# Expert gate and up projections rebuilt on split float32r operands, with the expert pipeline reordered across TensorE, VectorE, ScalarE and SP, plus a small reorder of the attention-phase VectorE work

A Trainium2 kernel in raw Bass, reviewed for correctness before it was run.

## The reference

~~~python
import numpy as np
import jax
import jax.numpy as jnp
def _softmax(x, axis=-1):
    return jax.nn.softmax(x, axis=axis)
def _gelu(x):
    return jax.nn.gelu(x, approximate=True)
def _silu(x):
    return jax.nn.silu(x)
def _sigmoid(x):
    return jax.nn.sigmoid(x)
def _layernorm(x, axis=-1, eps=1e-05):
    m = jnp.mean(x, axis=axis, keepdims=True)
    v = jnp.var(x, axis=axis, keepdims=True)
    return (x - m) / jnp.sqrt(v + eps)
def _scatter_add(tgt, idx, src, axis=0):
    return tgt.at[idx].add(src)
def _segment_sum(src, seg, n):
    return jax.ops.segment_sum(src, seg, n)
kernel_name = 'mk_seq_preln_d1_jaxref_r8_7ce3b1'
def setup_inputs(seed: int=0):
    np.random.seed(seed)
    _w = jnp.asarray
    def _L0_attn_setup():
        import jax, jax.numpy as jnp
        import numpy as np
        B, T, D, H = (4, 256, 128, 16)
        HEAD_DIM = D // H
        LOCAL_WINDOW = 64
        def _rotate_half(t):
            t1, t2 = jnp.split(t, 2, axis=-1)
            return jnp.concatenate([-t2, t1], axis=-1)
        def _apply_rope(q, k):
            Tq, d = (q.shape[2], q.shape[3])
            half = d // 2
            theta = 1.0 / 10000.0 ** (jnp.arange(half, dtype=jnp.float32) / half)
            pos = jnp.arange(Tq, dtype=jnp.float32)
            freqs = pos[:, None] * theta[None, :]
            freqs = jnp.concatenate([freqs, freqs], axis=-1)
            cos = jnp.cos(freqs)[None, None]
            sin = jnp.sin(freqs)[None, None]
            q = q * cos + _rotate_half(q) * sin
            k = k * cos + _rotate_half(k) * sin
            return (q, k)
        key = jax.random.key(seed)
        k1, k2, k3 = jax.random.split(key, 3)
        x = jax.random.normal(k1, (B, T, D), dtype=jnp.float32)
        Wqkv = jax.random.normal(k2, (D, 3 * D), dtype=jnp.float32) * 0.02
        Wout = jax.random.normal(k3, (D, D), dtype=jnp.float32) * 0.02
        return {'x': x, 'Wqkv': Wqkv, 'Wout': Wout}
    _L0_attn_in = _L0_attn_setup()
    def _L0_ffn_setup():
        import jax, jax.numpy as jnp
        import numpy as np
        B, S, D = (2, 256, 128)
        E, G, K = (32, 8, 4)
        H, SH = (256, 256)
        CAP_FACTOR = 1.25
        def _l2norm(v):
            n = jnp.linalg.norm(v, axis=-1, keepdims=True)
            return v / jnp.maximum(n, 1e-12)
        key = jax.random.key(seed)
        ks = jax.random.split(key, 10)
        x = jax.random.normal(ks[0], (B, S, D), jnp.float32)
        group_centroids = jax.random.normal(ks[1], (G, D), jnp.float32) * 0.02
        expert_centroids = jax.random.normal(ks[2], (E, D), jnp.float32) * 0.02
        bias = jnp.zeros((E,), jnp.float32)
        sd_in = 1.0 / np.sqrt(D).astype(np.float32)
        sd_h = 1.0 / np.sqrt(H).astype(np.float32)
        wg = jax.random.normal(ks[3], (E, D, H), jnp.float32) * sd_in
        wu = jax.random.normal(ks[4], (E, D, H), jnp.float32) * sd_in
        wd = jax.random.normal(ks[5], (E, H, D), jnp.float32) * sd_h
        sg = jax.random.normal(ks[6], (D, SH), jnp.float32) * sd_in
        su = jax.random.normal(ks[7], (D, SH), jnp.float32) * sd_in
        sd_w = jax.random.normal(ks[8], (SH, D), jnp.float32) * sd_h
        return dict(x=x, group_centroids=group_centroids, expert_centroids=expert_centroids, bias=bias, wg=wg, wu=wu, wd=wd, sg=sg, su=su, sd=sd_w)
    _L0_ffn_in = _L0_ffn_setup()
    _d = {'L0_attn_x': _L0_attn_in['x'], 'L0_attn_Wqkv': _L0_attn_in['Wqkv'], 'L0_attn_Wout': _L0_attn_in['Wout'], 'L0_ffn_group_centroids': _L0_ffn_in['group_centroids'], 'L0_ffn_expert_centroids': _L0_ffn_in['expert_centroids'], 'L0_ffn_bias': _L0_ffn_in['bias'], 'L0_ffn_wg': _L0_ffn_in['wg'], 'L0_ffn_wu': _L0_ffn_in['wu'], 'L0_ffn_wd': _L0_ffn_in['wd'], 'L0_ffn_sg': _L0_ffn_in['sg'], 'L0_ffn_su': _L0_ffn_in['su'], 'L0_ffn_sd': _L0_ffn_in['sd']}
    _x0 = _d['L0_attn_x']
    _d['L0_attn_x'] = jax.random.normal(jax.random.fold_in(jax.random.key(seed), 1), (4, 1024, 128), dtype=_x0.dtype)
    del _x0
    return _d
def reference(L0_attn_x, L0_attn_Wqkv, L0_attn_Wout, L0_ffn_group_centroids, L0_ffn_expert_centroids, L0_ffn_bias, L0_ffn_wg, L0_ffn_wu, L0_ffn_wd, L0_ffn_sg, L0_ffn_su, L0_ffn_sd):
    def _L0_attn_ref(x, Wqkv, Wout):
        import jax, jax.numpy as jnp
        import numpy as np
        B, T, D, H = (4, 256, 128, 16)
        HEAD_DIM = D // H
        LOCAL_WINDOW = 64
        def _rotate_half(t):
            t1, t2 = jnp.split(t, 2, axis=-1)
            return jnp.concatenate([-t2, t1], axis=-1)
        def _apply_rope(q, k):
            Tq, d = (q.shape[2], q.shape[3])
            half = d // 2
            theta = 1.0 / 10000.0 ** (jnp.arange(half, dtype=jnp.float32) / half)
            pos = jnp.arange(Tq, dtype=jnp.float32)
            freqs = pos[:, None] * theta[None, :]
            freqs = jnp.concatenate([freqs, freqs], axis=-1)
            cos = jnp.cos(freqs)[None, None]
            sin = jnp.sin(freqs)[None, None]
            q = q * cos + _rotate_half(q) * sin
            k = k * cos + _rotate_half(k) * sin
            return (q, k)
        Bx, Tx, C = x.shape
        h, d, w = (H, HEAD_DIM, LOCAL_WINDOW)
        qkv = x @ Wqkv
        q, k, v = jnp.split(qkv, 3, axis=-1)
        q = q.reshape(Bx, Tx, h, d).transpose(0, 2, 1, 3)
        k = k.reshape(Bx, Tx, h, d).transpose(0, 2, 1, 3)
        v = v.reshape(Bx, Tx, h, d).transpose(0, 2, 1, 3)
        q, k = _apply_rope(q, k)
        idx = jnp.arange(Tx)
        dist = idx[None, :] - idx[:, None]
        allowed = (dist <= 0) & (dist >= -(w - 1))
        scores = jnp.einsum('bhqd,bhkd->bhqk', q, k) / jnp.sqrt(jnp.float32(d))
        scores = jnp.where(allowed[None, None], scores, -jnp.inf)
        weights = jax.nn.softmax(scores, axis=-1)
        out = jnp.einsum('bhqk,bhkd->bhqd', weights, v)
        out = out.transpose(0, 2, 1, 3).reshape(Bx, Tx, C)
        return out @ Wout
    def _L0_ffn_ref(x, group_centroids, expert_centroids, bias, wg, wu, wd, sg, su, sd):
        import jax, jax.numpy as jnp
        import numpy as np
        B, S, D = (2, 256, 128)
        E, G, K = (32, 8, 4)
        H, SH = (256, 256)
        CAP_FACTOR = 1.25
        def _l2norm(v):
            n = jnp.linalg.norm(v, axis=-1, keepdims=True)
            return v / jnp.maximum(n, 1e-12)
        b, s, d = x.shape
        xf = x.reshape(-1, d)
        N = xf.shape[0]
        shared = jax.nn.silu(xf @ sg) * (xf @ su) @ sd
        xn = _l2norm(xf)
        group_scores = xn @ _l2norm(group_centroids).T
        n_top_groups = max(1, G // 2)
        _, top_group_idx = jax.lax.top_k(group_scores, n_top_groups)
        expert_scores = xn @ _l2norm(expert_centroids).T + bias
        expert_to_group = jnp.arange(E) // (E // G)
        sel = jnp.zeros((N, G), xf.dtype).at[jnp.arange(N)[:, None], top_group_idx].set(1.0)
        group_mask = sel[:, expert_to_group]
        masked = expert_scores * group_mask + (1.0 - group_mask) * -1000000000.0
        top_scores, top_idx = jax.lax.top_k(masked, K)
        gates = jax.nn.softmax(top_scores, axis=-1)
        capacity = max(1, int(N / E * K * CAP_FACTOR))
        flat_e = top_idx.reshape(-1)
        flat_g = gates.reshape(-1)
        tok = jnp.repeat(jnp.arange(N), K)
        onehot = jax.nn.one_hot(flat_e, E, dtype=jnp.int32)
        pos = jnp.cumsum(onehot, axis=0)[jnp.arange(N * K), flat_e] - 1
        keep = pos < capacity
        e_s = jnp.where(keep, flat_e, E)
        p_s = jnp.where(keep, pos, 0)
        buf = jnp.zeros((E + 1, capacity, d), xf.dtype).at[e_s, p_s].set(xf[tok])[:E]
        h = jax.nn.silu(jnp.einsum('ecd,edh->ech', buf, wg)) * jnp.einsum('ecd,edh->ech', buf, wu)
        out_e = jnp.einsum('ech,ehd->ecd', h, wd)
        gathered = out_e[flat_e, jnp.minimum(pos, capacity - 1)]
        contrib = gathered * (flat_g * keep.astype(xf.dtype))[:, None]
        routed = jnp.zeros_like(xf).at[tok].add(contrib)
        return (shared + routed).reshape(b, s, d)
    x = L0_attn_x
    x = x + _L0_attn_ref(_layernorm(x, axis=-1), L0_attn_Wqkv, L0_attn_Wout)
    x = x + _L0_ffn_ref(_layernorm(x, axis=-1), L0_ffn_group_centroids, L0_ffn_expert_centroids, L0_ffn_bias, L0_ffn_wg, L0_ffn_wu, L0_ffn_wd, L0_ffn_sg, L0_ffn_su, L0_ffn_sd)
    return x
_drawn_inputs = setup_inputs
def setup_inputs(seed=0):
    import zlib
    import numpy as np
    out = dict(_drawn_inputs(seed))
    spreads = {'L0_ffn_bias': (0.0, 0.1)}
    factors = {}
    for name, (base, spread) in spreads.items():
        noise = np.random.default_rng([zlib.crc32(name.encode()), seed]).standard_normal(out[name].shape)
        drawn = base * np.exp(spread * noise) if base else spread * noise
        out[name] = jnp.asarray(drawn.astype(out[name].dtype))
    for name, factor in factors.items():
        out[name] = (out[name] * factor).astype(out[name].dtype)
    return out
~~~

## The kernel before

This version passed the check below.

Parts that the change does not touch are left out, as marked.

~~~python
from collections import namedtuple
from contextlib import ExitStack
import concourse.bass as bass
from concourse import mybir
F32 = mybir.dt.float32
F32R = mybir.dt.float32r
BF16 = mybir.dt.bfloat16
U32 = mybir.dt.uint32
ALU = mybir.AluOpType
ACT = mybir.ActivationFunctionType
AX = mybir.AxisListType
P = 128
H, DH, WIN = 16, 8, 64
HALF = DH // 2
STRIP = 64
NS = P // STRIP
NG = H // NS
Q_HI, Q_MID, Q_LO = slice(0, 7, 3), slice(1, 5, 3), slice(2, 3)
K_HI, K_MID, K_LO = slice(0, 3), slice(3, 5), slice(6, 7)
PEN_ROW = 7 * DH
NU = H // 4
NEG = -1e30
NE, NGR, TOPG, TOPK = 32, 8, 4, 4
EPG = NE // NGR
FF = 256
EPS = 1e-5
Tile = namedtuple("Tile", "n half b")
def tile_of(half, b):
    return Tile(2 * half + b, half, b)
def constants(N, T):
# ... lines 31 to 46 left out
    fields = {
# ... lines 48 to 56 left out
        "numbers": np.tile(np.arange(NE), (P, 1)),
# ... lines 58 to 64 left out
def block_kernel(nc, x, w_qkv, w_out, group_c, expert_c, bias, w_g, w_u, w_d, s_g, s_u, s_d, const, out, where, cap):
    BT, T, D = x.shape
    N = BT * T
    NT = N // P
    NSLOT = NE * cap
    ST = cap // P
    SPAN = P + WIN
    ROW = D + 1
    OOB = float(1 << 20)
    QK_SCALE = float(DH) ** -0.5
    CH = cap // 2
    SHARED_EARLY = N // 1024
# ... lines 77 to 79 left out
    slots_d = nc.dram_tensor("expert_slots", [NSLOT, ROW], F32, kind="Internal").ap()
    pairs_d = nc.dram_tensor("pair_results", [N * TOPK, D], F32, kind="Internal").ap()
    slots_v = slots_d.rearrange("(e p j) c -> e p (j c)", p=P, j=ST)
    pairs_v = pairs_d.rearrange("(t p k) d -> t p (k d)", p=P, k=TOPK)
    with ExitStack() as ctx:
        def sb(name, shape, dt=F32):
            return ctx.enter_context(nc.sbuf_tensor(name, shape, dt))
        def sem(name):
            return ctx.enter_context(nc.semaphore(name))
        bank = [ctx.enter_context(nc.psum_tensor(f"bank{i}", [P, 512], F32)) for i in range(8)]
# ... lines 90 to 157 left out
        exr = sb("exr", [P, 1])
        oh = sb("oh", [P, TOPK, NE])
        msel = sb("msel", [P, 2, NE], BF16)
        macc = sb("macc", [P, 2, NE], BF16)
        ohp = sb("ohp", [P, TOPK, NE])
        posk = sb("posk", [P, TOPK])
        keep = sb("keep", [P, TOPK])
        slotf = sb("slotf", [P, TOPK])
        slotf2 = sb("slotf2", [P, TOPK])
        sidx = sb("sidx", [P, 2, TOPK], U32)
        sgw = sb("sgw", [P, FF])
        suw = sb("suw", [P, FF])
        sdw = sb("sdw", [P, 2, D])
        wgu = sb("wgu", [P, 2, 2, FF])
        wdn = sb("wdn", [P, 2, 2, D])
        sact = sb("sact", [P, 2, 2, 512])
        fill = sb("fill", [P, ST, ROW])
        xg = sb("xg", [P, 2, ST, ROW])
        xgT = sb("xgT", [P, 2, cap])
        hact = sb("hact", [P, 2, 2, cap])
        yout = sb("yout", [P, 2, ST, D])
        ypair = sb("ypair", [P, 2, ST])
        yidx = sb("yidx", [P, 2, ST], U32)
        rload = sb("rload", [P, 4, TOPK, D])
        names = """const_loaded x_first x_loaded attn_w_loaded w_loaded cent_loaded fill_done zero_done filled zeroed
        cent_sum cent_len cent_unit centT_done centT_evac casts
        ln1 ln2 pow_done xn_ready xnT_done xnT_evac qkv_done rope_ab rope_r v_evac
        v_prev split_hi split_rest split_mid split_lo qkT_done qT_evac kT_evac k_prev p1_scores p1_reduced negm mT_done mT_evac
        p2_scores exp_done pv_done pv_evac pvT_done recip onorm oT_done oT_evac wout_done x1_ready xf_ready xf_copied xfe_id
        xfT_done xfT_evac xfT_kept router_done sc_ready route gate_exp gate_done sel_ready acc_ready pos_done
        pos_read slots slot_ready sh_gu sh_act sh_mul sh_down sh_added
        xgT_done xgT_evac gu_done h_act h_mul down_done y_evac ypair_ready yidx_ready comb_step stored""".split()
        S = namedtuple("Semaphores", names)(*[sem(n) for n in names])
        dispatched = [sem(f"dispatched{b}") for b in range(2)]
        wgu_arrived = [sem(f"wgu_arrived{b}") for b in range(2)]
        wdn_arrived = [sem(f"wdn_arrived{b}") for b in range(2)]
        xg_arrived = [sem(f"xg_arrived{b}") for b in range(2)]
        y_sent = [sem(f"y_sent{b}") for b in range(2)]
        r_arrived = [sem(f"r_arrived{b}") for b in range(4)]
        def wait(eng, s, value):
            if not (isinstance(value, int) and value < 1):
                eng.wait_ge(s, value)
        def hold(eng):
            eng.nop(nofuse=True)
        def attention_steps(eng, step):
            FIRST = 6
            LAST = FIRST + (NT - 1 - FIRST) // 2 * 2
            def straight(tau):
                step(tau, *[tile_of((tau - k) // 2, (tau - k) % 2) if 0 <= tau - k < NT else None
                            for k in range(-1, 5)])
# ... lines 208 to 215 left out
        def lagged_steps(eng, step, count, ahead):
            FIRST = 3
            LAST = FIRST + (count - 1 - FIRST) // 2 * 2
# ... lines 219 to 234 left out
        def _(sp):
            sp.dma_start(cst[:, :], const).then_inc(S.const_loaded, 16)
            sp.dma_start(x_all[:, 0:4, :], x_v[:, 0:4, :]).then_inc(S.x_first, 16)
            def load_wgu(e, c):
                sp.dma_start(wgu[:, c, 0], w_g[e]).then_inc(wgu_arrived[c], 16)
                sp.dma_start(wgu[:, c, 1], w_u[e]).then_inc(wgu_arrived[c], 16)
            def load_wdn(e, c):
                sp.dma_start(wdn[:, c], w_d[e].rearrange("(h p) n -> p h n", p=P)).then_inc(wdn_arrived[c], 16)
            def load_slots(e, c):
                sp.dma_start(xg[:, c].rearrange("p j c -> p (j c)"), slots_v[e]).then_inc(xg_arrived[c], 16)
            sp.wait_ge(S.fill_done, 2)
            with sp.Fori(0, NE) as e:
                sp.dma_start(slots_v[e], fill[:, :, :].rearrange("p j c -> p (j c)")).then_inc(S.filled, 16)
            sp.wait_ge(S.zero_done, 1)
            with sp.Fori(0, NT) as t:
                sp.dma_start(pairs_v[t], rload[:, 0].rearrange("p k d -> p (k d)")).then_inc(S.zeroed, 16)
            for e in range(2):
                load_wgu(e, e)
                load_wdn(e, e)
            for b in range(2):
                sp.wait_ge(dispatched[b], 16 * TOPK * (NT // 2))
            for e in range(2):
                load_slots(e, e)
            with sp.Fori(0, (NE - 2) // 2) as i:
                for c in range(2):
                    e = 2 * i + (2 + c)
                    sp.wait_ge(S.xgT_done, 2 * (e - 1))
                    sp.wait_ge(S.ypair_ready, e - 1)
                    load_slots(e, c)
                    sp.wait_ge(S.gu_done, 8 * (e - 1))
                    load_wgu(e, c)
                    sp.wait_ge(S.down_done, e - 1)
                    load_wdn(e, c)
            for b in range(2):
                sp.wait_ge(y_sent[b], 16 * ST * (NE // 2))
            sp.wait_ge(S.zeroed, 16 * NT)
            for c in range(4):
                sp.dma_start(rload[:, c].rearrange("p k d -> p (k d)"), pairs_v[c]).then_inc(r_arrived[c], 16)
            with sp.Fori(0, NT // 4 - 1) as i:
                for c in range(4):
                    sp.wait_ge(S.comb_step, 4 * TOPK * i + TOPK * (c // 2 * 2 + 2) - (1 - c % 2))
                    sp.dma_start(rload[:, c].rearrange("p k d -> p (k d)"), pairs_v[4 * i + (c + 4)])\
                      .then_inc(r_arrived[c], 16)
        @block.gpsimd
        def _(pool):
            g = nc.gpsimd
            g.memset(mhalf[:, :], -0.5).then_inc(S.cent_len, 1)
            g.memset(fill[:, :, 0:D], 0.0).then_inc(S.fill_done, 1)
# ... lines 283 to 289 left out
            def step(tau, tn, tf, tp, ts, tw, tr):
# ... lines 291 to 296 left out
                if tr is not None:
                    pool.wait_ge(S.xfT_evac, tr.n + 1)
                    hold(pool)
                    g.tensor_copy(xfT_all[:, bass.ts(tr.n, P)], xfT[:, tr.b]).then_inc(S.xfT_kept, 1)
                if tw is not None or tn is not None:
                    lo, hi = (0 if tn is not None else 1), (3 if tw is not None else 1)
                    c = tn.b if tn is not None else tw.b
                    if tn is not None:
# ... lines 305 to 307 left out
                    if isinstance(tau, int) and tau == -1:
                        pool.wait_ge(S.cent_len, 1)
                    g.tensor_tensor(pout[:, c, lo:hi], pin[:, c, lo:hi], mhalf[:, lo:hi], ALU.pow)\
                     .then_inc(S.pow_done, 1)
                if tf is not None:
                    pool.wait_ge(S.split_mid, 2 * tf.n + 2)
                    r = r1[:, :].rearrange("p (w h d) -> p w h d", w=2, h=H)
                    g.tensor_tensor(qk[:, tf.b, 0, :, 2, :], r[:, 0], qk[:, tf.b, 0, :, 4, :], ALU.subtract)\
                     .then_inc(S.split_lo, 1)
                    g.tensor_tensor(qk[:, tf.b, 1, :, 6, :], r[:, 1], qk[:, tf.b, 1, :, 4, :], ALU.subtract)\
                     .then_inc(S.split_lo, 1)
                if tw is not None:
                    wait(pool, dispatched[tw.b], 16 * TOPK * tw.half)
                    hold(pool)
                    g.tensor_copy(xfe[:, tw.b, :, D:ROW], pair[:, bass.ds(tw.n, 1), :].rearrange("p o k -> p k o"))\
# ... lines 323 to 338 left out
            with pool.Fori(0, NE // 2) as i:
                for c in range(2):
                    e = 2 * i + c
                    pool.wait_ge(S.yidx_ready, e + 1)
                    pool.wait_ge(S.y_evac, 2 * e + 2)
                    hold(pool)
                    for j in range(ST):
# ... lines 346 to 350 left out
        def _(act):
# ... lines 352 to 364 left out
            def step(tau, tn, tf, tp, ts, tw, tr):
                if tr is not None:
                    act.wait_ge(S.xfT_done, tr.n + 1)
                    wait(act, S.router_done, tr.n - 1)
                    wait(act, S.xfT_kept, tr.n - 1)
                    a.copy(xfT[:, tr.b], bank[4][:, 3 * D:3 * D + P]).then_inc(S.xfT_evac, 1)
                if tf is not None:
                    act.wait_ge(S.xnT_done, tf.n + 1)
                    wait(act, S.qkv_done, tf.n - 1)
                    a.copy(xnT[:, tf.b], bank[3][:, 2 * P:3 * P]).then_inc(S.xnT_evac, 1)
                if tp is not None:
                    act.wait_ge(S.qkT_done, 2 * tp.n + 2)
# ... lines 377 to 384 left out
                if tw is not None:
                    act.wait_ge(S.oT_done, tw.n + 1)
                    wait(act, S.wout_done, tw.n - 1)
                    a.copy(oT[:, tw.b], bank[3][:, 0:P]).then_inc(S.oT_evac, 1)
                def high_parts(w):
                    if tf is not None:
# ... lines 391 to 412 left out
                if ts is not None:
                    act.wait_ge(S.pv_done, ts.n + 1)
                    wait(act, S.pvT_done, ts.n - 1)
                    a.copy(pvT[:, ts.b], bank[7][:, :]).then_inc(S.pv_evac, 1)
                if tp is not None:
                    act.wait_ge(S.mT_done, tp.n + 1)
                    wait(act, S.p2_scores, NU * (tp.n - 1))
                    a.copy(comb_mv[WIN:WIN + 3 * H, tp.b, :], bank[1][:, :].bitcast(BF16)[0:3 * H, 0:P])\
                     .then_inc(S.mT_evac, 1)
                if tf is not None:
# ... lines 423 to 426 left out
                    wait(act, S.v_prev, tf.n - 1)
                    a.copy(v_cur[:, b, :, 0:DH], v).then_inc(S.v_evac, 1)
                    a.copy(v_mix[WIN:P, b, :, 0:DH], v[0:WIN]).then_inc(S.v_evac, 1)
                    if not isinstance(tf.n, int) or tf.n:
                        act.wait_ge(S.v_evac, 2 * tf.n)
                        a.copy(v_mix[0:WIN, b, :, 0:DH], v_cur[WIN:P, 1 - b, :, 0:DH]).then_inc(S.v_prev, 1)
                    wait(act, S.p2_scores, NU * (tf.n - 1))
                    act.wait_ge(S.qkT_done, 2 * tf.n + 1)
                    a.copy(qT[:, b], bank[5][:, :].bitcast(BF16).rearrange("p (g t) -> p g t", g=NG))\
                     .then_inc(S.qT_evac, 1)
            attention_steps(act, step)
            def shared_step(m, _):
                if m is not None:
                    for h in range(2):
                        act.wait_ge(S.sh_gu, 4 * m.n + (2 * h + 1))
                        wait(act, S.sh_down, m.n - 1)
                        a.activation(sact[:, m.b, h], bank[h][:, :], ACT.Silu).then_inc(S.sh_act, 1)
            shared_steps(shared_step, 0, SHARED_EARLY)
            def expert_step(_, e, ed):
                def silu(ch):
                    for h in range(2):
                        act.wait_ge(S.gu_done, 8 * e.n + (4 * ch + 2 * h + 1))
                        a.activation(hact[:, e.b, h, ch * CH:(ch + 1) * CH], bank[2 + h][:, 0:CH], ACT.Silu)\
                         .then_inc(S.h_act, 1)
                if e is not None:
                    wait(act, S.down_done, e.n - 1)
                    silu(0)
                if ed is not None:
                    act.wait_ge(S.down_done, ed.n + 1)
                    wait(act, y_sent[ed.b], 16 * ST * ed.half)
                    a.copy(yout[:, ed.b, 0:4], bank[6][:, :].rearrange("p (j d) -> p j d", d=D))\
                     .then_inc(S.y_evac, 1)
                    a.copy(yout[:, ed.b, 4:ST], bank[7][:, 0:D].rearrange("p (j d) -> p j d", d=D))\
                     .then_inc(S.y_evac, 1)
                if e is not None:
                    silu(1)
            lagged_steps(act, expert_step, NE, True)
            shared_steps(shared_step, SHARED_EARLY, N // 512)
            with act.Fori(0, NT // 2) as i:
                act.wait_ge(S.comb_step, 2 * TOPK * (i + 1))
                act.dma_start(out_v[:, bass.ds(2 * i, 2), :], x_all[:, bass.ds(2 * i, 2), :]).then_inc(S.stored, 16)
            act.wait_ge(S.stored, 16 * NT // 2)
        @block.tensor
        def _(pe):
            mm = nc.tensor.matmul
            pe.wait_ge(S.casts, 15)
            pe.wait_ge(S.cent_unit, 1)
            nc.tensor.transpose(bank[0][:, 0:NGR + NE], cent_sq[:, :], ident[0:NGR + NE, 0:NGR + NE])\
              .then_inc(S.centT_done, 1)
            pe.wait_ge(S.attn_w_loaded, 16 * 3)
            pe.wait_ge(S.centT_evac, 1)
            def step(tau, tn, tf, tp, ts, tw, tr):
                def first_scores(u):
                    s, g4 = u % NS, u // NS * 4
                    bk = bank[u % 2]
                    wait(pe, S.p1_reduced, NU * tp.n + (u - 1) if not isinstance(tp.n, int) or tp.n else u - 1)
                    if u == 1:
                        wait(pe, S.mT_evac, tp.n)
                    mm(bk[:, :].rearrange("p (c j) -> p c j", c=4), ident_b[:, :],
                       maskq_b[:, :].unsqueeze(1).broadcast_to([P, 4, P]), start=True, stop=False,
                       skip_group_check=True)
                    rows = slice(STRIP * s, STRIP * (s + 1))
                    for hb in range(2):
                        for c in range(4):
                            last = mm(bk[hb * WIN:(hb + 1) * WIN, c * P:(c + 1) * P],
                                      qT[rows, tp.b, g4 + c, hb * WIN:(hb + 1) * WIN],
                                      kT[rows, tp.b, g4 + c, hb * WIN:hb * WIN + P], start=False, stop=(c == 3),
                                      skip_group_check=True)
                    last.then_inc(S.p1_scores, 1)
                def second_scores(u):
                    s, g4 = u % NS, u // NS * 4
                    bk = bank[2 + u % 2]
                    wait(pe, S.exp_done, NU * ts.n + (u - 1) if not isinstance(ts.n, int) or ts.n else u - 1)
                    for c in range(4):
                        mm(bk[:, c * P:(c + 1) * P], comb_st[0:WIN + 3 * H, NS * (g4 + c) + s, :],
                           comb_mv[0:WIN + 3 * H, ts.b, :], start=(c == 0), stop=False, skip_group_check=True)
                    rows = slice(STRIP * s, STRIP * (s + 1))
                    for c in range(4):
                        for hb in range(2):
                            at = c * P + hb * WIN
                            last = mm(bk[:, at:at + WIN], kT[rows, ts.b, g4 + c, hb * WIN:hb * WIN + P],
                                      qT[rows, ts.b, g4 + c, hb * WIN:(hb + 1) * WIN], start=False,
                                      stop=(c == 3 and hb == 1), skip_group_check=True)
                    last.then_inc(S.p2_scores, 1)
                def weighted_values(u):
                    pe.wait_ge(S.exp_done, NU * ts.n + (u + 1))
# ... lines 513 to 521 left out
                def transposed_parts(t, w):
# ... lines 523 to 525 left out
                    for gg in range(NG):
                        last = nc.tensor.transpose(
                            bank[5 + w][:, :].bitcast(BF16)[:, gg * P:(gg + 1) * P],
                            qk[:, t.b, w, NS * gg:NS * (gg + 1)].rearrange("p h c d -> p (h c d)"),
                            ident_b[:, :])
                    last.then_inc(S.qkT_done, 1)
                if tr is not None:
                    pe.wait_ge(S.xf_ready, tr.n + 1)
# ... lines 534 to 536 left out
                if tf is not None:
                    pe.wait_ge(S.xn_ready, tf.n + 1)
                    wait(pe, S.exp_done, NU * (tf.n - 2))
                    nc.tensor.transpose(bank[3][:, 2 * P:3 * P], xn[:, tf.b], ident[:, :]).then_inc(S.xnT_done, 1)
                if tp is not None:
                    wait(pe, S.pos_read, tp.n - 3)
# ... lines 543 to 548 left out
                if tf is not None:
                    pe.wait_ge(S.xnT_evac, tf.n + 1)
                    wait(pe, S.v_evac, 2 * tf.n)
                    if tr is not None:
                        pe.wait_ge(S.xfT_evac, tr.n + 1)
                    mm(bank[4][:, 0:3 * D], xnT[:, tf.b], wqkv[:, :], start=True, stop=True).then_inc(S.qkv_done, 1)
                if tp is not None:
                    pe.wait_ge(S.qT_evac, tp.n + 1)
# ... lines 557 to 559 left out
                if tw is not None:
                    pe.wait_ge(S.onorm, tw.n + 1)
                    if tf is not None:
                        pe.wait_ge(S.xnT_evac, tf.n + 1)
                    nc.tensor.transpose(bank[3][:, 0:P], on[:, tw.b], ident[:, :]).then_inc(S.oT_done, 1)
                if tp is not None:
                    first_scores(1)
                if tw is not None:
                    pe.wait_ge(S.oT_evac, tw.n + 1)
                    mm(bank[3][:, P:2 * P], oT[:, tw.b], wout[:, :], start=True, stop=True).then_inc(S.wout_done, 1)
                if tp is not None:
                    first_scores(2)
# ... lines 572 to 592 left out
                if ts is not None:
# ... lines 594 to 598 left out
                    for u in range(NU):
                        last = weighted_values(u)
                    last.then_inc(S.pv_done, 1)
                if tp is not None:
                    pe.wait_ge(S.p1_reduced, NU * tp.n + NU)
                    pe.wait_ge(S.negm, 4 * tp.n + 4)
                    hold(pe)
                    nc.tensor.transpose(bank[1][:, :].bitcast(BF16)[0:3 * H, 0:P],
                                        mp[:, tp.b].rearrange("p c h -> p (c h)"), ident_b[:, :])\
                      .then_inc(S.mT_done, 1)
                if tf is not None:
                    transposed_parts(tf, 0)
                if ts is not None:
                    pe.wait_ge(S.pv_evac, ts.n + 1)
                    pe.wait_ge(S.exp_done, NU * ts.n + NU)
                    for q in range(4):
                        last = nc.tensor.transpose(bank[2][:, q * P:(q + 1) * P], pvT[:, ts.b, q * P:(q + 1) * P],
                                                   ident[:, :])
                    last.then_inc(S.pvT_done, 1)
            attention_steps(pe, step)
            pe.wait_ge(S.w_loaded, 16 * 3)
# ... lines 620 to 624 left out
            def shared_step(m, md):
                if m is not None:
                    for h in range(2):
                        cols = slice(h * P, (h + 1) * P)
                        wait(pe, S.sh_act, 2 * m.n + (h - 1) if not isinstance(m.n, int) or m.n else 0)
                        mm(bank[h][:, :], sgw[:, cols], xfT_all[:, bass.ts(m.n, 512)], start=True, stop=True)\
                          .then_inc(S.sh_gu, 1)
                        wait(pe, S.sh_mul, 2 * m.n + (h - 1) if not isinstance(m.n, int) or m.n else 0)
                        mm(bank[2 + h][:, :], suw[:, cols], xfT_all[:, bass.ts(m.n, 512)], start=True, stop=True)\
                          .then_inc(S.sh_gu, 1)
                if md is not None:
                    pe.wait_ge(S.sh_mul, 2 * md.n + 2)
                    wait(pe, S.sh_added, md.n - 1)
                    for j in range(4):
                        for h in range(2):
                            last = mm(bank[4 + md.b][:, j * D:(j + 1) * D], sact[:, md.b, h, j * P:(j + 1) * P],
                                      sdw[:, h, :], start=(h == 0), stop=(h == 1))
                    last.then_inc(S.sh_down, 1)
            shared_steps(shared_step, 0, SHARED_EARLY)
            pe.wait_ge(S.sh_added, SHARED_EARLY)
            def expert_step(en, e, ed):
                def gate_up(ch):
                    for h in range(2):
                        for w in range(2):
                            wait(pe, (S.h_act, S.h_mul)[w],
                                 4 * e.n + (2 * ch + h - 1) if not isinstance(e.n, int) or e.n else 2 * ch + h - 1)
                            mm(bank[2 + 2 * w + h][:, 0:CH], wgu[:, e.b, w, h * P:(h + 1) * P],
                               xgT[:, e.b, ch * CH:(ch + 1) * CH], start=True, stop=True).then_inc(S.gu_done, 1)
                if e is not None:
                    pe.wait_ge(wgu_arrived[e.b], 32 * (e.half + 1))
                    pe.wait_ge(S.xgT_evac, 2 * e.n + 2)
                    gate_up(0)
                if ed is not None:
                    pe.wait_ge(wdn_arrived[ed.b], 16 * (ed.half + 1))
                    pe.wait_ge(S.h_mul, 4 * ed.n + 4)
                    wait(pe, S.y_evac, 2 * ed.n)
                    for j in range(ST):
                        for h in range(2):
                            last = mm(bank[6 + j // 4][:, j % 4 * D:(j % 4 + 1) * D],
                                      hact[:, ed.b, h, j * P:(j + 1) * P], wdn[:, ed.b, h, :],
                                      start=(h == 0), stop=(h == 1))
                    last.then_inc(S.down_done, 1)
                if en is not None:
                    pe.wait_ge(xg_arrived[en.b], 16 * (en.half + 1))
                    wait(pe, S.xgT_evac, 2 * en.n)
                    for j in range(ST):
                        tt = nc.tensor.transpose(bank[j // 4][:, j % 4 * P:(j % 4 + 1) * P], xg[:, en.b, j, 0:D],
                                                 ident[:, :])
                        if j == 3 or j == ST - 1:
                            tt.then_inc(S.xgT_done, 1)
                if e is not None:
                    gate_up(1)
            lagged_steps(pe, expert_step, NE, True)
            pe.wait_ge(S.h_act, 4 * NE)
            pe.wait_ge(S.h_mul, 4 * NE)
            shared_steps(shared_step, SHARED_EARLY, N // 512)
        @block.vector
        def _(dve):
            v = nc.vector
            fills = [
                v.memset(qk[:, :, :, :, :, :], 0.0),
                v.memset(v_cur[:, :, :, :], 0.0),
                v.memset(v_mix[:, :, :, :], 0.0),
                v.memset(ones_b[:, :], 1.0),
                v.memset(macc[:, 0], 0.0),
            ]
            for ins in fills:
                ins.then_inc(S.casts, 1)
# ... lines 693 to 697 left out
            casts = [
                v.tensor_copy(ident_b[:, :], ident),
                v.tensor_copy(before_b[:, :], field("before")),
                v.tensor_copy(maskq_b[:, :], field("maskq")),
# ... lines 702 to 715 left out
            def step(tau, tn, tf, tp, ts, tw, tr):
                def maxima(u):
                    m = mx[:, tp.b].rearrange("p (g s) -> p g s", s=NS)
                    s, g4 = u % NS, u // NS * 4
# ... lines 720 to 722 left out
                R = 12
# ... lines 724 to 759 left out
                def second_norm():
                    dve.wait_ge(S.pow_done, tau + 2)
                    wait(dve, dispatched[tw.b], 16 * TOPK * tw.half)
                    wait(dve, S.xfT_done, tw.n - 1)
                    v.tensor_scalar(xfe[:, tw.b, 0, 0:D], row(tw),
# ... lines 765 to 810 left out
                def earlier_keys():
                    if not isinstance(tp.n, int) or tp.n:
                        dve.wait_ge(S.kT_evac, tp.n)
                        wait(dve, S.p2_scores, NU * (tp.n - 1))
                        v.tensor_scalar(kT[:, tp.b, :, 0:WIN], kT[:, 1 - tp.b, :, P:SPAN],
                                        pen[:, bass.ds(tp.n, 1)], None, ALU.add).then_inc(S.k_prev, 1)
                def maxima(u):
                    m = mx[:, tp.b].rearrange("p (g s) -> p g s", s=NS)
                    s, g4 = u % NS, u // NS * 4
# ... lines 820 to 826 left out
                def minus_rest():
                    dve.wait_ge(S.negm, 4 * tp.n + 1)
                    v.scalar_tensor_tensor(nm[:, :], mx[:, tp.b], -1.0, mp[:, tp.b, 0], ALU.mult,
                                           ALU.subtract).then_inc(S.negm, 1)
                def minus_mid():
                    dve.wait_ge(S.negm, 4 * tp.n + 2)
                    v.tensor_copy(mp[:, tp.b, 1], nm[:, :]).then_inc(S.negm, 1)
                def minus_lo():
                    dve.wait_ge(S.negm, 4 * tp.n + 3)
                    v.tensor_tensor(mp[:, tp.b, 2], nm[:, :], mp[:, tp.b, 1], ALU.subtract).then_inc(S.negm, 1)
                def scores():
                    dve.wait_ge(S.router_done, tr.n + 1)
# ... lines 839 to 883 left out
                def marks_b():
                    dve.wait_ge(S.route, R * tr.n + 12)
                    wait(dve, S.pos_done, tr.n - 1)
                    with nc.allow_low_precision("marks are 0 or 1"):
                        v.tensor_reduce(msel[:, tr.b], oh[:, :, :].rearrange("p k e -> p e k"), AX.X, ALU.add)\
                         .then_inc(S.sel_ready, 1)
# ... lines 890 to 900 left out
                def slots_a():
                    dve.wait_ge(S.slots, 4 * tr.n + 1)
                    v.tensor_scalar(keep[:, :], posk[:, :], float(cap), None, ALU.is_lt).then_inc(S.slots, 1)
                    v.scalar_tensor_tensor(slotf[:, :], ei8[:, 0:TOPK], float(cap), posk[:, :], ALU.mult,
                                           ALU.add).then_inc(S.slots, 1)
                def slots_b():
# ... lines 907 to 909 left out
                def slots_c():
                    dve.wait_ge(S.slots, 4 * tr.n + 4)
                    wait(dve, dispatched[tr.b], 16 * TOPK * tr.half)
                    v.tensor_scalar(sidx[:, tr.b], slotf2[:, :], OOB, None, ALU.add).then_inc(S.slot_ready, 1)
                def gates_a():
# ... lines 915 to 918 left out
                    v.scalar_tensor_tensor(gates[:, bass.ds(tr.n, 1), :].rearrange("p o k -> p (o k)"), ex4[:, tr.b],
                                           exr[:, :], keep[:, :], ALU.mult, ALU.mult).then_inc(S.gate_done, 1)
                def at(tile, operation, *args):
                    if tile is not None:
                        operation(*args)
                at(tw, weight_sums)
                at(tn, first_stats)
                at(tw, over_sums)
                at(tn, first_mean)
                at(tp, earlier_keys)
                at(tr, scores)
                at(tn, first_var)
                at(tr, groups_a)
                at(tr, groups_b)
                at(tf, rotate, 0)
                at(tr, groups_c)
                at(tf, rotate, 1)
                at(tr, groups_d)
                at(tp, maxima, 0)
                at(tf, rotate, 2)
                at(tr, masked_a)
                at(tr, masked_b)
                at(tw, add_attention)
                at(tr, experts_a)
                at(tp, maxima, 1)
                at(tw, second_stats)
                at(tr, experts_b)
                at(tw, second_mean)
                at(tr, marks_a)
                at(tw, second_var)
                at(tr, marks_b)
                at(tp, maxima, 2)
                at(tw, length_a)
                at(tf, rest)
                at(tw, length_b)
                at(tf, middle, 0)
                at(tw, length_c)
                at(tf, middle, 1)
                at(tp, maxima, 3)
                at(tr, positions_a)
                at(tp, minus_hi)
# ... lines 960 to 974 left out
                    for h in range(2):
                        dve.wait_ge(S.sh_act, 2 * m.n + (h + 1))
                        dve.wait_ge(S.sh_gu, 4 * m.n + (2 * h + 2))
                        v.tensor_tensor(sact[:, m.b, h], sact[:, m.b, h], bank[2 + h][:, :], ALU.mult)\
                         .then_inc(S.sh_mul, 1)
                if md is not None:
                    dve.wait_ge(S.sh_down, md.n + 1)
                    xs = x_all[:, bass.ds(4 * md.n, 4), :]
                    v.tensor_tensor(xs, xs, bank[4 + md.b][:, :].rearrange("p (t d) -> p t d", d=D), ALU.add)\
                     .then_inc(S.sh_added, 1)
            shared_steps(shared_step, 0, SHARED_EARLY)
            def expert_step(en, e, ed):
                def times_up(ch):
                    for h in range(2):
                        dve.wait_ge(S.h_act, 4 * e.n + (2 * ch + h + 1))
                        dve.wait_ge(S.gu_done, 8 * e.n + (4 * ch + 2 * h + 2))
                        hs = hact[:, e.b, h, ch * CH:(ch + 1) * CH]
                        v.tensor_tensor(hs, hs, bank[4 + h][:, 0:CH], ALU.mult).then_inc(S.h_mul, 1)
                if e is not None:
                    times_up(0)
                if ed is not None:
                    dve.wait_ge(S.ypair_ready, ed.n + 1)
                    wait(dve, y_sent[ed.b], 16 * ST * ed.half)
                    v.tensor_copy(yidx[:, ed.b], ypair[:, ed.b]).then_inc(S.yidx_ready, 1)
                if en is not None:
                    dve.wait_ge(xg_arrived[en.b], 16 * (en.half + 1))
                    wait(dve, S.yidx_ready, en.n - 1)
                    v.tensor_copy(ypair[:, en.b], xg[:, en.b, :, D]).then_inc(S.ypair_ready, 1)
                    wait(dve, S.gu_done, 8 * (en.n - 1))
                    dve.wait_ge(S.xgT_done, 2 * en.n + 1)
                    v.tensor_copy(xgT[:, en.b, 0:4 * P], bank[0][:, :]).then_inc(S.xgT_evac, 1)
                    dve.wait_ge(S.xgT_done, 2 * en.n + 2)
                    v.tensor_copy(xgT[:, en.b, 4 * P:cap], bank[1][:, 0:cap - 4 * P]).then_inc(S.xgT_evac, 1)
                if e is not None:
                    times_up(1)
            lagged_steps(dve, expert_step, NE, True)
            shared_steps(shared_step, SHARED_EARLY, N // 512)
            dve.wait_ge(S.sh_added, N // 512)
            with dve.Fori(0, NT // 4) as i:
                for pair_c in ((0, 1), (2, 3)):
                    for c in pair_c:
                        dve.wait_ge(r_arrived[c], 16 * (i + 1))
                    for k in range(TOPK):
                        for c in pair_c:
                            t = 4 * i + c
                            xt = x_all[:, bass.ds(t, 1), :].rearrange("p o d -> p (o d)")
                            if k:
                                dve.wait_ge(S.comb_step, 4 * TOPK * i + (TOPK * pair_c[0] + 2 * k - 1 + c % 2))
                            gk = gates[:, bass.ds(t, 1), k:k + 1].rearrange("p o k -> p (o k)")
                            v.scalar_tensor_tensor(xt, rload[:, c, k], gk, xt, ALU.mult, ALU.add)\
                             .then_inc(S.comb_step, 1)
_INS = ["L0_attn_x", "L0_attn_Wqkv", "L0_attn_Wout", "L0_ffn_group_centroids", "L0_ffn_expert_centroids",
        "L0_ffn_bias", "L0_ffn_wg", "L0_ffn_wu", "L0_ffn_wd", "L0_ffn_sg", "L0_ffn_su", "L0_ffn_sd"]
def kernel(**inputs):
# ... lines 1029 to 1034 left out
    for name in _INS:
        a = _np.ascontiguousarray(inputs[name])
        arrays[f"in_{name}_dram"] = a
        args.append(nc.dram_tensor(f"in_{name}_dram", a.shape, _mybir.dt.from_np(a.dtype), kind="ExternalInput").ap())
    shape = inputs["L0_attn_x"].shape
    const, where, cap = constants(shape[0] * shape[1], shape[1])
    arrays["constants_dram"] = const
    args.append(nc.dram_tensor("constants_dram", const.shape, _mybir.dt.float32, kind="ExternalInput").ap())
    args.append(nc.dram_tensor("out_0_dram", shape, _mybir.dt.float32, kind="ExternalOutput").ap())
    block_kernel(nc, *args, where, cap)
    r = _run(nc, [arrays], core_ids=[0])
    return r.results[0]["out_0_dram"]
~~~

## The change

The gate and up matmuls of each expert stop using plain fp32 operands. Weights and transposed tokens are each split into a rounded float32r high part and a float32r remainder, and three accumulating products (hi·hi, hi·lo, lo·hi) restore near-fp32 accuracy. ScalarE makes the weights' high part, and VectorE makes their remainder and both token parts. Transposes and evacuation of the next expert move to the front of each step so that the operands are ready before that expert's matmuls, and `maxima(0)` moves slightly later in the attention step.

~~~diff
--- before.py
+++ after.py
@@ -172,9 +172,10 @@
         wdn = sb("wdn", [P, 2, 2, D])
         sact = sb("sact", [P, 2, 2, 512])
         fill = sb("fill", [P, ST, ROW])
         xg = sb("xg", [P, 2, ST, ROW])
-        xgT = sb("xgT", [P, 2, cap])
+        wgu_parts = sb("wgu_parts", [P, 2, 2, 2, FF], F32R)
+        xgT_parts = sb("xgT_parts", [P, 2, 2, cap], F32R)
         hact = sb("hact", [P, 2, 2, cap])
         yout = sb("yout", [P, 2, ST, D])
         ypair = sb("ypair", [P, 2, ST])
         yidx = sb("yidx", [P, 2, ST], U32)
@@ -185,9 +186,9 @@
         v_prev split_hi split_rest split_mid split_lo qkT_done qT_evac kT_evac k_prev p1_scores p1_reduced negm mT_done mT_evac
         p2_scores exp_done pv_done pv_evac pvT_done recip onorm oT_done oT_evac wout_done x1_ready xf_ready xf_copied xfe_id
         xfT_done xfT_evac xfT_kept router_done sc_ready route gate_exp gate_done sel_ready acc_ready pos_done
         pos_read slots slot_ready sh_gu sh_act sh_mul sh_down sh_added
-        xgT_done xgT_evac gu_done h_act h_mul down_done y_evac ypair_ready yidx_ready comb_step stored""".split()
+        xgT_done xgT_hi xgT_lo wgu_hi wgu_lo gu_done h_act h_mul down_done y_evac ypair_ready yidx_ready comb_step stored""".split()
         S = namedtuple("Semaphores", names)(*[sem(n) for n in names])
         dispatched = [sem(f"dispatched{b}") for b in range(2)]
         wgu_arrived = [sem(f"wgu_arrived{b}") for b in range(2)]
         wdn_arrived = [sem(f"wdn_arrived{b}") for b in range(2)]
@@ -260,9 +261,9 @@
                     e = 2 * i + (2 + c)
                     sp.wait_ge(S.xgT_done, 2 * (e - 1))
                     sp.wait_ge(S.ypair_ready, e - 1)
                     load_slots(e, c)
-                    sp.wait_ge(S.gu_done, 8 * (e - 1))
+                    sp.wait_ge(S.wgu_lo, e - 1)
                     load_wgu(e, c)
                     sp.wait_ge(S.down_done, e - 1)
                     load_wdn(e, c)
             for b in range(2):
@@ -441,14 +442,18 @@
                         act.wait_ge(S.sh_gu, 4 * m.n + (2 * h + 1))
                         wait(act, S.sh_down, m.n - 1)
                         a.activation(sact[:, m.b, h], bank[h][:, :], ACT.Silu).then_inc(S.sh_act, 1)
             shared_steps(shared_step, 0, SHARED_EARLY)
-            def expert_step(_, e, ed):
+            def expert_step(en, e, ed):
                 def silu(ch):
                     for h in range(2):
                         act.wait_ge(S.gu_done, 8 * e.n + (4 * ch + 2 * h + 1))
                         a.activation(hact[:, e.b, h, ch * CH:(ch + 1) * CH], bank[2 + h][:, 0:CH], ACT.Silu)\
                          .then_inc(S.h_act, 1)
+                if en is not None:
+                    act.wait_ge(wgu_arrived[en.b], 32 * (en.half + 1))
+                    wait(act, S.gu_done, 8 * (en.n - 1))
+                    a.copy(wgu_parts[:, en.b, 0], wgu[:, en.b]).then_inc(S.wgu_hi, 1)
                 if e is not None:
                     wait(act, S.down_done, e.n - 1)
                     silu(0)
                 if ed is not None:
@@ -647,13 +652,26 @@
                     for h in range(2):
                         for w in range(2):
                             wait(pe, (S.h_act, S.h_mul)[w],
                                  4 * e.n + (2 * ch + h - 1) if not isinstance(e.n, int) or e.n else 2 * ch + h - 1)
-                            mm(bank[2 + 2 * w + h][:, 0:CH], wgu[:, e.b, w, h * P:(h + 1) * P],
-                               xgT[:, e.b, ch * CH:(ch + 1) * CH], start=True, stop=True).then_inc(S.gu_done, 1)
+                            for wp, xp in ((0, 0), (0, 1), (1, 0)):
+                                last = mm(bank[2 + 2 * w + h][:, 0:CH],
+                                          wgu_parts[:, e.b, wp, w, h * P:(h + 1) * P],
+                                          xgT_parts[:, e.b, xp, ch * CH:(ch + 1) * CH],
+                                          start=(wp + xp == 0), stop=(wp == 1))
+                            last.then_inc(S.gu_done, 1)
+                if en is not None:
+                    pe.wait_ge(xg_arrived[en.b], 16 * (en.half + 1))
+                    wait(pe, S.xgT_lo, 2 * en.n)
+                    for j in range(ST):
+                        tt = nc.tensor.transpose(bank[j // 4][:, j % 4 * P:(j % 4 + 1) * P], xg[:, en.b, j, 0:D],
+                                                 ident[:, :])
+                        if j == 3 or j == ST - 1:
+                            tt.then_inc(S.xgT_done, 1)
                 if e is not None:
-                    pe.wait_ge(wgu_arrived[e.b], 32 * (e.half + 1))
-                    pe.wait_ge(S.xgT_evac, 2 * e.n + 2)
+                    pe.wait_ge(S.wgu_hi, e.n + 1)
+                    pe.wait_ge(S.wgu_lo, e.n + 1)
+                    pe.wait_ge(S.xgT_lo, 2 * e.n + 2)
                     gate_up(0)
                 if ed is not None:
                     pe.wait_ge(wdn_arrived[ed.b], 16 * (ed.half + 1))
                     pe.wait_ge(S.h_mul, 4 * ed.n + 4)
@@ -663,16 +681,8 @@
                             last = mm(bank[6 + j // 4][:, j % 4 * D:(j % 4 + 1) * D],
                                       hact[:, ed.b, h, j * P:(j + 1) * P], wdn[:, ed.b, h, :],
                                       start=(h == 0), stop=(h == 1))
                     last.then_inc(S.down_done, 1)
-                if en is not None:
-                    pe.wait_ge(xg_arrived[en.b], 16 * (en.half + 1))
-                    wait(pe, S.xgT_evac, 2 * en.n)
-                    for j in range(ST):
-                        tt = nc.tensor.transpose(bank[j // 4][:, j % 4 * P:(j % 4 + 1) * P], xg[:, en.b, j, 0:D],
-                                                 ident[:, :])
-                        if j == 3 or j == ST - 1:
-                            tt.then_inc(S.xgT_done, 1)
                 if e is not None:
                     gate_up(1)
             lagged_steps(pe, expert_step, NE, True)
             pe.wait_ge(S.h_act, 4 * NE)
@@ -933,11 +943,11 @@
                 at(tf, rotate, 0)
                 at(tr, groups_c)
                 at(tf, rotate, 1)
                 at(tr, groups_d)
-                at(tp, maxima, 0)
                 at(tf, rotate, 2)
                 at(tr, masked_a)
+                at(tp, maxima, 0)
                 at(tr, masked_b)
                 at(tw, add_attention)
                 at(tr, experts_a)
                 at(tp, maxima, 1)
@@ -989,23 +999,32 @@
                         dve.wait_ge(S.h_act, 4 * e.n + (2 * ch + h + 1))
                         dve.wait_ge(S.gu_done, 8 * e.n + (4 * ch + 2 * h + 2))
                         hs = hact[:, e.b, h, ch * CH:(ch + 1) * CH]
                         v.tensor_tensor(hs, hs, bank[4 + h][:, 0:CH], ALU.mult).then_inc(S.h_mul, 1)
+                if en is not None:
+                    dve.wait_ge(xg_arrived[en.b], 16 * (en.half + 1))
+                    wait(dve, S.yidx_ready, en.n - 1)
+                    v.tensor_copy(ypair[:, en.b], xg[:, en.b, :, D]).then_inc(S.ypair_ready, 1)
+                    wait(dve, S.gu_done, 8 * (en.n - 1))
+                    hi, lo = xgT_parts[:, en.b, 0], xgT_parts[:, en.b, 1]
+                    halves = ((bank[0], 0, 4 * P), (bank[1], 4 * P, cap))
+                    for q, (bk, at, to) in enumerate(halves):
+                        dve.wait_ge(S.xgT_done, 2 * en.n + (q + 1))
+                        v.tensor_copy(hi[:, at:to], bk[:, 0:to - at]).then_inc(S.xgT_hi, 1)
+                    for q, (bk, at, to) in enumerate(halves):
+                        dve.wait_ge(S.xgT_hi, 2 * en.n + (q + 1))
+                        v.tensor_tensor(lo[:, at:to], bk[:, 0:to - at], hi[:, at:to].bitcast(F32), ALU.subtract)\
+                         .then_inc(S.xgT_lo, 1)
                 if e is not None:
                     times_up(0)
                 if ed is not None:
                     dve.wait_ge(S.ypair_ready, ed.n + 1)
                     wait(dve, y_sent[ed.b], 16 * ST * ed.half)
                     v.tensor_copy(yidx[:, ed.b], ypair[:, ed.b]).then_inc(S.yidx_ready, 1)
                 if en is not None:
-                    dve.wait_ge(xg_arrived[en.b], 16 * (en.half + 1))
-                    wait(dve, S.yidx_ready, en.n - 1)
-                    v.tensor_copy(ypair[:, en.b], xg[:, en.b, :, D]).then_inc(S.ypair_ready, 1)
-                    wait(dve, S.gu_done, 8 * (en.n - 1))
-                    dve.wait_ge(S.xgT_done, 2 * en.n + 1)
-                    v.tensor_copy(xgT[:, en.b, 0:4 * P], bank[0][:, :]).then_inc(S.xgT_evac, 1)
-                    dve.wait_ge(S.xgT_done, 2 * en.n + 2)
-                    v.tensor_copy(xgT[:, en.b, 4 * P:cap], bank[1][:, 0:cap - 4 * P]).then_inc(S.xgT_evac, 1)
+                    dve.wait_ge(S.wgu_hi, en.n + 1)
+                    v.tensor_tensor(wgu_parts[:, en.b, 1], wgu[:, en.b], wgu_parts[:, en.b, 0].bitcast(F32),
+                                    ALU.subtract).then_inc(S.wgu_lo, 1)
                 if e is not None:
                     times_up(1)
             lagged_steps(dve, expert_step, NE, True)
             shared_steps(shared_step, SHARED_EARLY, N // 512)
~~~

## The check

The check is the build for the chip, then a run in the instruction-level simulator with its race detector on. The run must end, and the outputs must be finite and agree with the reference within bounds. The ways it can end:

A. it passes
B. a data race: two accesses to the same memory (SBUF, PSUM or DRAM) that nothing orders, a PSUM bank conflict among them
C. a semaphore race: a wait that different increments can meet, or an increment or clear that is not ordered with a wait and can change what the wait sees
D. deadlock or hang: instructions wait on each other for ever, whether the build finds the cycle, the simulator stops, or the run times out
E. NaN or inf turns up in an output or on the way
F. wrong values: finite, but they differ from the reference by more than the check allows
G. a read of memory that was never written or still holds another tile's data, or an access out of bounds
H. the build refuses the kernel: no space, an operand or instruction that the hardware rules do not allow, or a check of the builder such as low-precision accumulation
I. the chip stops the program with an error

## The review, before the run

Sizes: N = 4096, NT = 32, cap = 640, ST = 5, CH = 320, NE = 32. The body of `lagged_steps` is not shown, but the waits fix its lags.
- The old PE step waited for `xgT_evac` of `e` before transposing `en`, and the buffers are two deep, so `en` = e+1.
- PE needs `h_mul` 4·ed+4 before `gate_up(1)` of `e`, so `ed` cannot be `e`. The old `yidx_ready` wait excludes anything earlier than e-1, so `ed` = e-1.

**VectorE order in the expert step (least trusted).** The `en` block now opens the step and still contains `wait(dve, S.yidx_ready, en.n - 1)`. This guards `ypair[:, en.b]`, last read by the `yidx` copy of expert en-2, which is `ed` of the same step. The only visible increment is VectorE's own `v.tensor_copy(yidx[:, ed.b], ypair[:, ed.b]).then_inc(S.yidx_ready, 1)`. Pool only waits on it. That copy now stands after the `en` block, where it used to stand before it.

By step:
- Step -1: en = 0, the value is -1, so no wait is emitted.
- Step 0: en = 1, the value is 0, so no wait is emitted. `ed` is None, so there is no increment.
- Step 1: en = 2, the wait is for 1. The count is 0. The first increment (ed = 0) is later in this same step, on the same in-order queue.

VectorE therefore waits for its own later instruction. Before the change the count was exactly en-1 at this point, so there was no slack to absorb the move.

The others follow. SP can deliver expert 2's slots, since `xgT_done` ≥ 2 and `ypair_ready` ≥ 1 hold. PE can transpose expert 2 and start `gate_up(0)` of expert 1, but `times_up` never runs for expert 1. `h_mul` stops at 4, and PE stops at a later `h_mul` wait. Pool waits for `yidx_ready` 1. Nothing outside VectorE can release it.

**Other counts, found consistent.**
- `gu_done`: one increment per three-matmul group, 2·2·2 = 8 per expert, so `8 * (en.n - 1)` covers expert en-2, the last reader of both parts buffers.
- `wgu_hi`, `wgu_lo`: one per expert. PE waits for both at e+1. SP reloads `wgu` for expert e at `wgu_lo` ≥ e-1, after both readers of expert e-2.
- `xgT_hi`, `xgT_lo`: two per expert. PE overwrites banks 0 and 1 only at `xgT_lo` ≥ 2·en, after both the copy and the subtraction have read them.
- ScalarE rewriting the weights' high part: `gu_done` implies VectorE's earlier read, since PE waited for `wgu_lo` first.
- Banks 2–5: the `h_act`/`h_mul` waits at k-1 are unchanged and cover the use two groups earlier.
- `wgu_arrived`: 32 means both loads have landed. VectorE reads `wgu` only after `wgu_hi`.

**Matmul group and operands.** `start` is set only at (0,0) and `stop` only at (1,0). The output is 320 fp32 columns, inside one bank. Groups in one bank do not interleave. Every float32r tensor is written as F32R and read back through `.bitcast(F32)`. Each subtraction has at most one PSUM input. The local `at` shadows nothing used there.

**Space.** The parts add 8 KiB + 10 KiB and drop 5 KiB per partition. The visible buffers leave room in trn2's usable SBUF, though hidden allocations are not summed.

**Numerics.** Dropping lo·lo costs only a second-order term. No new uninitialised read appears.

**Attention reorder.** `maxima(0)` now follows `rotate(2)` and `masked_a`. PE issues the qkv matmul before `first_scores(0)`, and `first_scores(2)` is the first to need this reduction. No visible wait points back.

Chances: A 4, B 2, C 1, D 88, E 0, F 1, G 1, H 3, I 0.

Forecast: D.

## The result

The version deadlocked.

~~~text
DeadlockException: Deadlock detected!
simulate(): machine quiescent with 25 timeline(s) still parked — deadlock:
  core 0 I-1354: parked on SemWait { wait: SyncWait { sync_type: semaphore, id: 178, ant_name: Some("gu_done"), wait_mode: sem_ge_imm, wait_value: Some(15), wait_reg: None }, receive_overhead_ns: 8 }
  core 0 I-1356: parked on DeviceAcquire { device: Engine { engine: Activation, component: WAIT_STAGE }, role: OTHER, parts: DeviceParts { mask: 65535, mode: 0 } }
  core 0 I-138: parked on SemWait { wait: SyncWait { sync_type: semaphore, id: 181, ant_name: Some("down_done"), wait_mode: sem_ge_reg, wait_value: None, wait_reg: Some("SP_tmp_103") }, receive_overhead_ns: 0 }
  core 0 I-3725: parked on DeviceAcquire { device: Engine { engine: PE, component: WAIT_STAGE }, role: OTHER, parts: DeviceParts { mask: 65535, mode: 0 } }
  core 0 I-3725: parked on SemWait { wait: SyncWait { sync_type: semaphore, id: 180, ant_name: Some("h_mul"), wait_mode: sem_ge_imm, wait_value: Some(5), wait_reg: None }, receive_overhead_ns: 29 }
  core 0 I-3726: parked on DeviceAcquire { device: Engine { engine: PE, component: WAIT_STAGE }, role: OTHER, parts: DeviceParts { mask: 65535, mode: 0 } }
  core 0 I-3727: parked on DeviceAcquire { device: Engine { engine: PE, component: WAIT_STAGE }, role: OTHER, parts: DeviceParts { mask: 65535, mode: 0 } }
  core 0 I-3729: parked on DeviceAcquire { device: Engine { engine: PE, component: WAIT_STAGE }, role: OTHER, parts: DeviceParts { mask: 65535, mode: 0 } }
  core 0 I-3730: parked on DeviceAcquire { device: Engine { engine: PE, component: WAIT_STAGE }, role: OTHER, parts: DeviceParts { mask: 65535, mode: 0 } }
  core 0 I-3731: parked on DeviceAcquire { device: Engine { engine: PE, component: WAIT_STAGE }, role: OTHER, parts: DeviceParts { mask: 65535, mode: 0 } }
  core 0 I-3733: parked on DeviceAcquire { device: Engine { engine: PE, component: WAIT_STAGE }, role: OTHER, parts: DeviceParts { mask: 65535, mode: 0 } }
  core 0 I-3734: parked on DeviceAcquire { device: Engine { engine: PE, component: WAIT_STAGE }, role: OTHER, parts: DeviceParts { mask: 65535, mode: 0 } }
  core 0 I-5569: parked on SemWait { wait: SyncWait { sync_type: semaphore, id: 184, ant_name: Some("yidx_ready"), wait_mode: sem_ge_imm, wait_value: Some(1), wait_reg: None }, receive_overhead_ns: 7 }
  core 0 I-5571: parked on DeviceAcquire { device: Engine { engine: DVE, component: WAIT_STAGE }, role: OTHER, parts: DeviceParts { mask: 65535, mode: 0 } }
[cut]
~~~

## The repair

A later version passed the same check. Against the failing version:

~~~diff
--- before.py
+++ after.py
@@ -994,38 +994,38 @@
                      .then_inc(S.sh_added, 1)
             shared_steps(shared_step, 0, SHARED_EARLY)
             def expert_step(en, e, ed):
                 def times_up(ch):
                     for h in range(2):
                         dve.wait_ge(S.h_act, 4 * e.n + (2 * ch + h + 1))
                         dve.wait_ge(S.gu_done, 8 * e.n + (4 * ch + 2 * h + 2))
                         hs = hact[:, e.b, h, ch * CH:(ch + 1) * CH]
                         v.tensor_tensor(hs, hs, bank[4 + h][:, 0:CH], ALU.mult).then_inc(S.h_mul, 1)
+                if ed is not None:
+                    dve.wait_ge(S.ypair_ready, ed.n + 1)
+                    wait(dve, y_sent[ed.b], 16 * ST * ed.half)
+                    v.tensor_copy(yidx[:, ed.b], ypair[:, ed.b]).then_inc(S.yidx_ready, 1)
                 if en is not None:
                     dve.wait_ge(xg_arrived[en.b], 16 * (en.half + 1))
                     wait(dve, S.yidx_ready, en.n - 1)
                     v.tensor_copy(ypair[:, en.b], xg[:, en.b, :, D]).then_inc(S.ypair_ready, 1)
                     wait(dve, S.gu_done, 8 * (en.n - 1))
                     hi, lo = xgT_parts[:, en.b, 0], xgT_parts[:, en.b, 1]
                     halves = ((bank[0], 0, 4 * P), (bank[1], 4 * P, cap))
                     for q, (bk, at, to) in enumerate(halves):
                         dve.wait_ge(S.xgT_done, 2 * en.n + (q + 1))
                         v.tensor_copy(hi[:, at:to], bk[:, 0:to - at]).then_inc(S.xgT_hi, 1)
                     for q, (bk, at, to) in enumerate(halves):
                         dve.wait_ge(S.xgT_hi, 2 * en.n + (q + 1))
                         v.tensor_tensor(lo[:, at:to], bk[:, 0:to - at], hi[:, at:to].bitcast(F32), ALU.subtract)\
                          .then_inc(S.xgT_lo, 1)
                 if e is not None:
                     times_up(0)
-                if ed is not None:
-                    dve.wait_ge(S.ypair_ready, ed.n + 1)
-                    wait(dve, y_sent[ed.b], 16 * ST * ed.half)
-                    v.tensor_copy(yidx[:, ed.b], ypair[:, ed.b]).then_inc(S.yidx_ready, 1)
                 if en is not None:
                     dve.wait_ge(S.wgu_hi, en.n + 1)
                     v.tensor_tensor(wgu_parts[:, en.b, 1], wgu[:, en.b], wgu_parts[:, en.b, 0].bitcast(F32),
                                     ALU.subtract).then_inc(S.wgu_lo, 1)
                 if e is not None:
                     times_up(1)
             lagged_steps(dve, expert_step, NE, True)
             shared_steps(shared_step, SHARED_EARLY, N // 512)
             dve.wait_ge(S.sh_added, N // 512)
~~~

## Which parts matter

Each of these was run through the same check:

- only the part of the repair at lines 1003 to 1003 (from `if en is not None:`) of the failing version: failed with a data race ("RaceCondition: Single-core race (core 0) / READ(yidx) without proper synchronization with prior op WRITE(yidx) which is DVE instruction #1717, but this READ is only synchronized with DVE instructions through #1709. / Prior Instruction I-5588 : DVE TensorCopy wait:S[ypair_ready]>=1 out=[dt.uint32@yidx_set:[[10, 128], [1, 5]]] in=[dt.float32@ypair_set:[[10, 128], [1, 5]]]  update:S[yidx_ready]++1")
- only the part of the repair at lines 1019 to 1022 (from `if ed is not None:`) of the failing version: deadlocked, as before

## Why

**The fault.** In the VectorE `expert_step`, the change moved the `en` block to the top of the step and left the `ed` block below `times_up(0)`. The `en` block contains `wait(dve, S.yidx_ready, en.n - 1)`. The only visible increment of that semaphore is in the `ed` block: `v.tensor_copy(yidx[:, ed.b], ypair[:, ed.b]).then_inc(S.yidx_ready, 1)`.

In code order within one step, the waiter now comes first and the holder comes later on the same engine. VectorE works in order, so it waits for its own later instruction.

The waits that are shown put the experts one apart: `e` = `en` - 1 and `ed` = `en` - 2.
- For `en` = 0 and `en` = 1 the values are -1 and 0, so `wait` emits nothing.
- For `en` = 2 the value is 1, while the count is still 0. The copy for `ed` = 0 stands further down in that step.
- In the version before, that copy preceded the wait, so the count was exactly 1.

**How the message comes about.** The step has `en` = 2, `e` = 1, `ed` = 0.
- VectorE: the tool shows I-5569 on `yidx_ready`, immediate value 1. Pool also waits for that semaphore, but inside a `Fori` with a loop-dependent value. With I-5571 queued at DVE, the parked wait is VectorE's.
- TensorE: `times_up` has run for expert 0 only, so `h_mul` is 4. `gate_up(0)` of expert 1 needs 3 and 4 and passes, and the down matmuls of expert 0 need 4. `gate_up(1)` issues its first gate group, which takes `gu_done` to 13. Its first up group then needs 4 + 2 + 0 - 1 = 5. That is I-3725, parked on `h_mul` 5.
- ScalarE: `silu(1)` of expert 1 passes 13 for h = 0 and needs 8 + 4 + 2 + 1 = 15 for h = 1. That is I-1354, parked on `gu_done` 15.
- SP: I-138 waits on `down_done` with a register value. By count this is expert 3, needing 2 where 1 is reached. The tool does not print the value.

**The repair.** It moves the `ed` block above the `en` block. The increment for `en` - 2 now precedes the wait that needs it.

This is a cure. The wait is kept, and it guards a real hazard: dropping it from the failing order would let `ypair[:, en.b]` be overwritten before the `yidx` copy of expert `en` - 2 reads it.

**What the part runs show.** Both halves of the move are needed.
- The insertion alone gets past the blocked wait but leaves two copies of the block. Pool is released by the first copy's increment, and the second copy then rewrites `yidx`. The numbers agree: from #1709 (first copy) come the `ypair` copy, two high copies, two subtractions and two `times_up` products, so #1717 is the second copy.
- The deletion alone removes every visible increment of `yidx_ready`, and it deadlocked as before.

**What has no part in it.** The float32r split, the three-product group, the TensorE reorder and the moved `maxima(0)` are unchanged in the version that passed.

**Not settled.** The body of `lagged_steps` is left out. The one-step lags are inferred from the waits, though every printed value fits them. The tool's list is cut, so the place where Pool stands is not shown.

## On a chip

It would hang on a chip as well: VectorE's queue is strictly first-in, first-out, so the increment behind the wait can never be reached. The Trainium skill's page "Debugging Trainium Hangs" lists an unsatisfiable set of semaphore waits as a usual cause of kernel hangs, ending in an execution timeout. The queue order is stated on the skill's PSUM page; the rest follows from the code, and no chip run is shown.

## The review in hindsight

The review was right in letter and cause. The deciding step was to list who increments `yidx_ready`, find only VectorE's own copy, and count by step: "Step 1: en = 2, the wait is for 1. The count is 0." It also compared this with the old order and saw that the count had been exactly `en` - 1, so the move had no slack.

Its account of TensorE held too: "`h_mul` stops at 4" agrees with TensorE parked on `h_mul` 5. It left that stop as "a later `h_mul` wait", although the formula in `gate_up` gives 5 for the first up group of `gate_up(1)`, and ScalarE's 15 could have been counted the same way. That is lack of precision, not an error.

Its verdicts on the float32r group, the space, the weights' and token parts and the moved `maxima(0)` are supported by the later version, which keeps all of them and passes.

## What to carry to other kernels

When a block is moved within an engine's step, list every semaphore it waits for and find who increments it; if they all come from the same engine, the increments that the wait counts must stay earlier in that engine's program order. Count the first trip on which the wait takes effect, since with a helper like this kernel's `wait` negative or zero values emit nothing and the early trips run cleanly. If the producing block is moved along with the waiter, check its own waits in the same way and keep one copy of it: a duplicate got past this deadlock but released a reader on the first copy's increment and raced with the second.
